# A change to a kernel

A Trainium2 kernel in raw Bass. Each change is traced through the code before it is run; then its result is given, and at the end why.

## The inputs

From the reference program:

~~~python
kernel_name = 'mk_gnn_preln_d2_gnn_r32_62fa8a'
~~~

The reference program's inputs, by name, type and shape:

~~~text
x: float32 [1250, 128]
src: int32 [20000]
dst: int32 [20000]
edge_attr_4: float32 [20000, 4]
L0_gnn_W: float32 [128, 128]
L0_gnn_b_W: float32 [128]
L0_gnn_a_src: float32 [128]
L0_gnn_a_dst: float32 [128]
L0_gnn_a_b: float32 [1]
L0_gnn_res_W: float32 [128, 128]
L0_gnn_res_b: float32 [128]
L0_gnn_Wi: float32 [384, 128]
L0_gnn_Wh_g: float32 [384, 128]
L0_gnn_bi: float32 [384]
L0_gnn_bh: float32 [384]
L1_gnn_W_edge: float32 [4, 128, 128]
L1_gnn_b_edge: float32 [4, 128]
L1_gnn_W_ih: float32 [384, 128]
L1_gnn_W_hh: float32 [384, 128]
L1_gnn_b_ih: float32 [384]
L1_gnn_b_hh: float32 [384]
~~~

## The kernel

This version passes the check below. Parts that the changes do not touch are left out, as marked.

~~~python
from contextlib import ExitStack
from collections import namedtuple
import numpy as np
import concourse.bass as bass
from concourse import mybir
ALU = mybir.AluOpType
ACT = mybir.ActivationFunctionType
AX = mybir.AxisListType
F32 = mybir.dt.float32
F16 = mybir.dt.float16
BF16 = mybir.dt.bfloat16
F8 = mybir.dt.float8e4
I32 = mybir.dt.int32
U16 = mybir.dt.uint16
P = 128
N = 1250
E = 20000
TYPES = 4
STEPS = 4
NT = -(-N // P)
NP = NT * P
LAST = N - (NT - 1) * P
ET = -(-E // P)
EFULL = E // P
EREST = E - EFULL * P
GROUP = 6
LANE_PARTS = 3
SIXTH = 10923
WIN = 64
NW = NP // WIN
ETP = -(-ET // GROUP) * GROUP
assert all((n * SIXTH) >> 16 == n // GROUP for n in range(2 * P))
SLOTS = NW * ETP
CELLS = NT * WIN
HALF = CELLS // 2
# ... lines 36 to 38 left out
SPLIT = 4096.0
# ... lines 40 to 43 left out
EPS = 1e-5
# ... lines 45 to 47 left out
W_GAT, W_RES, W_GI, W_GH, W_EDGE, W_IH, W_HH, NWT = 0, 1, 2, 5, 8, 12, 15, 18
B_W, A_SRC, A_DST, B_RES, B_GI, B_GH, B_IH, B_HH, B_EDGE, NB = 0, 1, 2, 3, 4, 7, 10, 13, 16, 20
def build(nc, x, src, dst, attr, W, b_W, a_src, a_dst, a_b, res_W, res_b, Wi, Wh_g, bi, bh,
          W_edge, b_edge, W_ih, W_hh, b_ih, b_hh, out):
    with ExitStack() as ctx:
        def sb(name, shape, dt):
            return ctx.enter_context(nc.sbuf_tensor(name, shape, dt))
# ... lines 55 to 60 left out
        ident = sb("ident", [P, P], F32)
        diff = sb("diff", [P, P], F32)
        ones = sb("ones", [P, P], F32)
        iota = sb("iota", [P, CELLS], F16)
        iota_w = sb("iota_w", [P, NW], F32)
        base_w = sb("base_w", [P, NW], F32)
        row_up = sb("row_up", [P, 2], F32)
# ... lines 68 to 74 stand in the diff
        a_rows = sb("a_rows", [P, P], F32)
        far = sb("far", [P, 1], F32)
        store = sb("store", [P, ETP * P], BF16)
        used = [0]
        def carve(shape, dt, size):
            lo, n = used[0], size * int(np.prod(shape))
# ... lines 81 to 92 left out
        best = carve([2, P], F32, 4)
# ... lines 94 to 110 left out
        win_hi = sb("win_hi", [P, 2], F32)
        below = sb("below", [P, 2, NW], F32)
        above = sb("above", [P, 2, NW], F32)
# ... lines 114 to 122 stand in the diff
        packed = sb("packed", [P, NT * P], U16)
        wide = sb("wide", [P, NT * P + (TYPES + 1) * ETP], F32)
        pair_sum = sb("pair_sum", [P, NT * P], U16)
# ... lines 126 to 132 left out
        deg = sb("deg", [TYPES, NP], F32)
        absent = sb("absent", [P, NT * P], F32)
        masked = absent
        s_rows = sb("s_rows", [P, NT * P], F32)
# ... lines 137 to 143 left out
        denom_r = sb("denom_r", [P, 1], F32)
        s_dst = sb("s_dst", [P, NT], F32)
        ab_col = sb("ab_col", [P, 1], F32)
# ... lines 147 to 157 stand in the diff
        rstd = sb("rstd", [P, NT], F32)
        nmr = sb("nmr", [P, NT], F32)
        count32 = wide[:, 0:NT * P]
# ... lines 161 to 169 left out
        wn = sb("wn", [P, NWT, P], F32)
        wT = sb("wT", [P, NWT, P], F32)
        brow = sb("brow", [NB, P], F32)
        bcol = sb("bcol", [P, NB], F32)
        gb = sb("gb", [P, 2, 4], F32)
        bedge = sb("bedge", [TYPES, P], F32)
        outn = wn[:, 0:NT]
        big = ps("big", [P, 4, 512])
        small = ps("small", [P, 4, 512])
        psA, psB, psC, psD = (small[:, q] for q in range(4))
        smallf = small[:].rearrange("p b c -> p (b c)")
        bigf = big[:].rearrange("p b c -> p (b c)")
        L = sems("ld_", "attr src dst x w0 w1 w2 w3 w4 w5 w6 bias ab bedge out")
# ... lines 183 to 189 stand in the diff
        T = sems("t_", "ps hi lo init init_lo")
        X = sems("x_", "ps sum stats hT_ps hT")
        F = sems("f_", "ps out")
        V = sems("v_", "total total_ps verdict general")
        Z = sems("z_", "weights cells slot pair window counts sums kept biased zero nodes nodes_sb taken")
        block = ctx.enter_context(nc.Block())
        def fwin(f):
            return f.rearrange("p (i d) -> p i d", i=NT)
        def there(n):
# ... lines 199 to 208 stand in the diff
            return (n * 2 + half) * ETP + k * GROUP + u
        def cell_banks(layer, q):
            if layer == 1:
                return psC, psD
            return ((big[:, 2], big[:, 3]), (psB, psC))[q]
# ... lines 214 to 220 stand in the diff
            sp.wait_ge(C.pads, 4)
            for v, t, s in ((dst, dst_r, L.dst), (src, src_r, L.src)):
                sp.dma_start(t[:, 0], v[0:P * P].rearrange("(k e) -> k e", e=P)).then_inc(s, 16)
# ... lines 224 to 226 left out
            sp.dma_start(attr_r[:, 0], attr[0:P * P].rearrange("(k e) t -> k e t", e=P)).then_inc(L.attr, 16)
            sp.dma_start(attr_r[0:rest, 1], attr[P * P:EFULL * P].rearrange("(k e) t -> k e t", e=P)
                         ).then_inc(L.attr, 16)
            sp.dma_start(attr_r[rest:rest + 1, 1, 0:EREST],
                         attr[EFULL * P:E].rearrange("(k e) t -> k e t", k=1)).then_inc(L.attr, 16)
            sp.dma_start(xn[:, 0:NT - 1], x[0:(NT - 1) * P].rearrange("(i p) d -> p i d", p=P)).then_inc(L.x, 16)
            sp.dma_start(xn[0:LAST, NT - 1], x[(NT - 1) * P:N]).then_inc(L.x, 16)
            for c in range(NCH):
# ... lines 235 to 238 left out
                else:
                    sp.dma_start(out[c * CH:c * CH + P], outn[:, 2 * c]).then_inc(L.out, 16)
                    sp.dma_start(out[c * CH + P:N], outn[0:LAST, 2 * c + 1]).then_inc(L.out, 16)
            sp.wait_ge(L.out, 16 * (NCH + 1))
        @block.gpsimd
        def _(pool):
            g = nc.gpsimd
            g.memset(dst_r, PAD_DST).then_inc(C.pads, 1)
            g.memset(src_r[:, 1], 0).then_inc(C.pads, 1)
            g.memset(attr_r[:, 1], 0.0).then_inc(C.pads, 1)
            g.memset(xn[:, NT - 1], 0.0).then_inc(C.pads, 1)
            kw = dict(allow_small_or_imprecise_dtypes=True)
            g.iota(diff[:], pattern=[[1, P]], base=0, channel_multiplier=-1, **kw).then_inc(C.iota, 1)
            g.iota(iota_w[:], pattern=[[1, NW]], base=0, channel_multiplier=0, **kw).then_inc(C.iota, 1)
            g.iota(base_w[:], pattern=[[CELLS, NW]], base=0, channel_multiplier=0, **kw).then_inc(C.iota, 1)
# ... lines 254 to 262 stand in the diff
            g.memset(Wh[:, :, P:P + 1], 1.0).then_inc(C.const, 1)
            g.memset(pick[:], 0.0).then_inc(C.pool0, 1)
# ... lines 265 to 284 stand in the diff
                    last = g.tensor_tensor(cell_w[:, half], fields[:, 2],
                                           base_w[:, bass.ds(2 * J + half, 1)].to_broadcast([P, ETP]), ALU.subtract)
                last.then_inc(Z.cells, 1)
# ... lines 288 to 299 left out
        def _(act):
# ... lines 301 to 318 left out
            def layernorm_relu(r, tiles=range(NT)):
                act.wait_ge(S0.norm, r + 1)
                for i in tiles:
                    last = a.activation(hn[:, i], xn[:, i], ACT.Relu, bias=nmr[:, i:i + 1],
                                        scale=rstd[:, i:i + 1])
# ... lines 324 to 347 left out
            def exponentials(n):
                act.wait_ge(K.shift, n + 1)
                if later(n):
                    act.wait_ge(K.probT, n)
                a.activation(exp_a[:], masked[:], ACT.Exp, bias=shift_col[:, 0:1])
                a.activation(exp_b[:], masked[:], ACT.Exp, bias=shift_col[:, 1:2], scale=SLOPE).then_inc(K.exps, 1)
            def probs_out(n):
                act.wait_ge(K.probT, n + 1)
                if later(n):
                    act.wait_ge(K.agg, n)
                a.copy(probT[:], smallf[:, 0:NP]).then_inc(K.probsb, 1)
            def attn_out(n, J):
                act.wait_ge(K.recip, n + 1)
                a.activation(attn[:, bass.ds(J, 1)].rearrange("p a d -> p (a d)"), psD[:, 0:P], ACT.Copy,
# ... lines 362 to 368 stand in the diff
                if there(J - 3):
                    probs_out(J - 3)
                if there(J - 4):
                    attn_out(J - 4, J - 4)
                if there(J - 2):
                    exponentials(J - 2)
                if there(J):
                    evac(J, 0)
                if there(J - 1):
# ... lines 378 to 415 stand in the diff
                if not first:
                    act.wait_ge(G.ee, g - 1)
                a.activation(rz[:, q, 0], bank_rz[:, 0:CH], ACT.Tanh, bias=gb[:, layer, 0:1], scale=0.5)
                a.activation(rz[:, q, 1], bank_rz[:, CH:2 * CH], ACT.Tanh, bias=gb[:, layer, 1:2], scale=0.5)
                a.activation(hnb[:, q], bank_n[:, CH:2 * CH], ACT.Identity, bias=gb[:, layer, 3:4],
                             scale=0.5).then_inc(G.rz, 1)
# ... lines 422 to 426 left out
            def first_cells(after_first):
                cell_gates(0, 0, 0, True)
                after_first()
                for c in range(NCH):
                    if c + 1 < NCH:
                        cell_gates(0, c + 1, (c + 1) % 2, c == 0)
                    cell_new(c, c % 2, c < 2)
            def slow_counts(n):
                act.wait_ge(Z.window, 2 * n + 3)
                o = count32.rearrange("p (i d) -> p i d", i=NT)
                for half in range(2):
                    last = a.copy(o[:, :, half * WIN:(half + 1) * WIN].rearrange("p (b i) d -> p b i d", b=2),
                                  big[:, 2 * half:2 * half + 2, 0:HALF].rearrange("p b (i d) -> p b i d", d=WIN))
                last.then_inc(Z.counts, 1)
# ... lines 441 to 446 stand in the diff
                    slow_counts(J)
                    absences(NT + J)
                    counts_out(NT + J)
                    exponentials(NT + J)
                    probs_out(NT + J)
# ... lines 452 to 458 stand in the diff
                a.activation(h16[0][:, tiles, 0], hn[:, tiles], ACT.Copy, scale=SPLIT).then_inc(T.init, 1)
            act.wait_ge(X.hT_ps, 1)
            a.copy(hT[:], smallf[:, 0:NP]).then_inc(X.hT, 1)
            def b_out(s, c, parity):
# ... lines 463 to 465 left out
                a.activation(Bs[:, q].rearrange("p (q t) n -> p q (t n)", q=2), big[:, 2 * q:2 * q + 2],
                             ACT.Copy, scale=UNIT / SPLIT).then_inc(G.B_sb, 1)
            def split_hi(s, c, k, parity):
                act.wait_ge(T.ps, NCH * s + k + 1)
                a.activation(h16[parity][:, 2 * c:2 * c + 2, 0],
                             psB[:, 0:CH].rearrange("p (i d) -> p i d", d=P), ACT.Copy,
                             scale=SPLIT).then_inc(T.hi, 1)
# ... lines 473 to 507 left out
        def _(dve):
            v = nc.vector
            n = [0]
            def link(ins):
                n[0] += 1
                ins.then_inc(S0.chain, 1)
                dve.wait_ge(S0.chain, n[0])
# ... lines 515 to 529 left out
            v.tensor_tensor(ranks[:, :, 1], below[:], row_down[:].unsqueeze(2).to_broadcast([P, 2, NW]),
                            ALU.mult).then_inc(S0.ranks, 1)
            dve.wait_ge(L.src, 48)
            v.tensor_scalar(tmp_i[:, 2], src_r, 7, 6, ALU.logical_shift_right, ALU.logical_shift_left)
            link(v.tensor_scalar(tmp_i[:, 3], src_r, P - 1, None, ALU.bitwise_and))
# ... lines 535 to 540 stand in the diff
                last = v.tensor_tensor(notb[:, t], attr_r[:, :, :, t], best, ALU.is_lt)
            link(last)
            link(v.tensor_tensor(notb[:, 1], notb[:, 1], notb[:, 0], ALU.mult))
            link(v.tensor_tensor(notb[:, 2], notb[:, 2], notb[:, 1], ALU.mult))
            link(v.tensor_scalar(fields_r[:, 1], notb[:, 0], float(BASE - 1), 1.0, ALU.mult, ALU.add))
            link(v.scalar_tensor_tensor(fields_r[:, 1], notb[:, 1], float(BASE ** 2 - BASE), fields_r[:, 1],
# ... lines 547 to 566 stand in the diff
            link(last)
# ... lines 568 to 591 stand in the diff
                dve.sem_inc(K.taken, 1)
                with dve.Fori(0, tiles, GROUP) as k:
# ... lines 594 to 615 left out
            def row_max(n, J):
# ... lines 617 to 631 left out
                v.scalar_tensor_tensor(shift_col[:, 1:2], sd, SLOPE, lmax_col[:], ALU.mult,
                                       ALU.subtract).then_inc(K.shift, 1)
            def weigh(n):
                dve.wait_ge(K.exps, n + 1)
                v.tensor_tensor(exp_a[:], exp_a[:], exp_b[:], ALU.max).then_inc(K.larger, 1)
                dve.wait_ge(K.larger, n + 1)
                dve.wait_ge(K.counted, n + 1)
                v.tensor_tensor(exp_a[:], exp_a[:], count[:], ALU.mult).then_inc(K.probs, 1)
            def reciprocals(n):
                dve.wait_ge(K.agg, n + 1)
                v.tensor_scalar(denom[:], psD[:, P:P + 1], 1e-30, None, ALU.max).then_inc(K.denom, 1)
                dve.wait_ge(K.denom, n + 1)
                if later(n):
                    dve.wait_ge(K.attn, n)
                v.reciprocal(denom_r[:], denom[:]).then_inc(K.recip, 1)
            def turn(J):
                if there(J):
# ... lines 649 to 668 stand in the diff
            v.tensor_reduce(total[:, 1:2], excess_sum[:], AX.X, ALU.add).then_inc(V.total, 1)
            dve.wait_ge(V.total_ps, 1)
            v.tensor_scalar(verdict[:, 0:1], big[0:1, 0, 0:1], float(E), None, ALU.not_equal)
# ... lines 672 to 678 stand in the diff
                    dve.wait_ge(G.vv, g)
                v.scalar_tensor_tensor(uu, rz[:, q, 0], 1.0, hnb[:, q], ALU.add, ALU.mult).then_inc(G.uu, 1)
# ... lines 681 to 683 left out
                v.scalar_tensor_tensor(vv[:, q], cell_banks(layer, q)[1][:, 0:CH], gb[:, layer, 2:3], uu,
                                       ALU.add, ALU.add).then_inc(G.vv, 1)
            def cell_back(c, g, q):
                dve.wait_ge(G.n, g + 1)
                cs = slice(c * CH, (c + 1) * CH)
                v.tensor_tensor(dd, hT[:, cs], nn[:, q], ALU.subtract).then_inc(G.dd, 1)
# ... lines 690 to 707 left out
            def first_cells(after_first):
                for c in range(NCH):
                    cell_front(0, c, c % 2, c < 2)
                    if c == 0:
                        after_first()
                    if c + 2 < NCH:
                        attention_in(c + 2)
                    if c > 0:
                        cell_back(c - 1, c - 1, (c - 1) % 2)
                    if c > 1:
                        layer_sum(c - 2)
                cell_back(NCH - 1, NCH - 1, (NCH - 1) % 2)
                layer_sum(NCH - 2)
                layer_sum(NCH - 1)
            def slow_hots(n, kind):
                dve.wait_ge(Z.cells, n + 1)
                dve.sem_inc(Z.taken, 1)
                for half in range(2):
                    with dve.Fori(0, ETP // GROUP) as k:
                        for u in range(GROUP):
                            dve.wait_ge(Z.slot, slow_edges(n, half, k, u) + 1)
# ... lines 729 to 731 left out
                            v.tensor_scalar(lane_slot[:, u], iota[:, 0:P],
                                            fields[:, 0, bass.ds(GROUP * k + u, 1)], None,
                                            ALU.is_equal).then_inc(Z.pair, 1)
# ... lines 735 to 742 stand in the diff
                v.memset(by_type[:, TYPES * ETP:], 1.0).then_inc(Z.weights, 1)
                dve.wait_ge(Z.weights, 1)
# ... lines 745 to 748 left out
                    reciprocals(NT + J)
                attention_in(0)
# ... lines 751 to 756 stand in the diff
            dve.wait_ge(X.stats, NCH)
# ... lines 758 to 763 stand in the diff
            for k, tiles in enumerate((slice(0, EARLY), slice(EARLY, NT))):
                dve.wait_ge(T.init, k + 1)
                v.scalar_tensor_tensor(h16[0][:, tiles, 1], hn[:, tiles], SPLIT, h16[0][:, tiles, 0], ALU.mult,
                                       ALU.subtract).then_inc(T.init_lo, 1)
            dve.wait_ge(X.hT, 1)
            dve.wait_ge(S0.bias2, 1)
            def split_lo(s, c, k, parity):
                dve.wait_ge(T.hi, NCH * s + k + 1)
                v.scalar_tensor_tensor(h16[parity][:, 2 * c:2 * c + 2, 1],
                                       psB[:, 0:CH].rearrange("p (i d) -> p i d", d=P), SPLIT,
                                       h16[parity][:, 2 * c:2 * c + 2, 0], ALU.mult,
                                       ALU.subtract).then_inc(T.lo, 1)
# ... lines 776 to 818 left out
            for c in range(NCH):
                dve.wait_ge(F.ps, c + 1)
                v.tensor_tensor(outn[:, 2 * c:2 * c + 2], xn[:, 2 * c:2 * c + 2],
                                (psB, psC)[c % 2][:, 0:CH].rearrange("p (i d) -> p i d", d=P),
                                ALU.add).then_inc(F.out, 1)
        @block.tensor
        def _(pe):
            t_ = nc.tensor
            mm = t_.matmul
            pe.wait_ge(C.ident, 1)
            pe.wait_ge(S0.ranks, 1)
            for b in range(2):
# ... lines 831 to 877 stand in the diff
                for b in range(2):
                    mm(big[:, 2 * half + b, 0:HALF], zero16[:, 0:P], zero16[:], start=True, stop=False,
                       skip_group_check=True)
                first, tiles, ahead = tiles_of
                with pe.Fori(0, tiles, GROUP) as k:
                    tile = nc.s_assert_within(first + k, 0, ETP - GROUP, skip_runtime_bounds_check_because=
                                              "first is a tile of edges, and the groups from it on end within ETP")
                    before = pe.snap(ahead + k)
                    for u in range(0, GROUP, 2):
                        pe.wait_ge(K.pair, before + u + 2)
                        for slot in (u, u + 1):
                            for b in range(2):
                                last = mm(big[:, 2 * half + b, 0:HALF],
                                          lane_hot[:, bass.ds(tile + slot, 1)].rearrange("p a l -> p (a l)"),
                                          cell_hot[:, slot, b * HALF:(b + 1) * HALF],
# ... lines 893 to 905 stand in the diff
                                  stop=(b == 1), skip_group_check=True)
                last.then_inc(K.countT, 1)
            def prob_turn(n, counted):
                pe.wait_ge(K.probs, n + 1)
                pe.wait_ge(K.absent, counted)
                pe.wait_ge(K.counted, counted)
                for i in range(NT):
                    last = t_.transpose(smallf[:, i * P:(i + 1) * P], exp_a[:, i * P:(i + 1) * P], ident[:])
                last.then_inc(K.probT, 1)
            def aggregate(n):
                pe.wait_ge(K.probsb, n + 1)
                if later(n):
                    pe.wait_ge(K.attn, n)
                for i in range(NT):
                    last = mm(psD[:, 0:P + 1], probT[:, i * P:(i + 1) * P], Wh[:, i], start=(i == 0),
# ... lines 921 to 978 stand in the diff
                bank_rz, bank_n = cell_banks(layer, q)
                r, z, nx, nh = bank_rz[:, 0:CH], bank_rz[:, CH:2 * CH], bank_n[:, 0:CH], bank_n[:, CH:2 * CH]
# ... lines 981 to 991 left out
            def residual(c):
# ... lines 993 to 995 left out
                mm(big[:, c % 2, 0:CH], wT[:, W_RES], hT[:, c * CH:(c + 1) * CH], start=True, stop=False,
                   skip_group_check=True)
                for i in range(2):
                    last = mm(big[:, c % 2, i * P:(i + 1) * P], attn[:, 2 * c + i], ident[:], start=False, stop=(i == 1),
                              skip_group_check=True)
                last.then_inc(G.a_ps, 1)
            def nodes_turn(c):
                pe.wait_ge(G.h, c + 1)
                if c >= 2:
                    pe.wait_ge(X.sum, c - 1)
                for i in range(2):
# ... lines 1007 to 1027 stand in the diff
                    for b in range(2):
                        mm(big[:, 2 * half + b, 0:HALF], zero16[:, 0:P], zero16[:], start=True, stop=False,
                           skip_group_check=True)
                    with pe.Fori(0, ETP // GROUP) as k:
                        for u in range(GROUP):
                            pe.wait_ge(Z.pair, slow_edges(n, half, k, u) + 1)
# ... lines 1034 to 1041 left out
                    last.then_inc(Z.window, 1)
            def slow_count_turn(n, J):
                pe.wait_ge(Z.counts, J + 2)
                pe.wait_ge(K.probsb, n)
                for i in range(NT):
                    last = t_.transpose(smallf[:, i * P:(i + 1) * P], count32[:, i * P:(i + 1) * P], ident[:])
                last.then_inc(K.countT, 1)
# ... lines 1049 to 1057 stand in the diff
                pe.sem_inc(Z.biased, 1)
                with pe.Fori(0, NT) as J:
                    slow_window(J)
                    slow_count_turn(NT + J, J)
# ... lines 1062 to 1072 stand in the diff
            for lo, hi in spans():
                last = mm(bigf[:, lo:hi], bedge[:], deg[:, lo:hi], start=True, stop=True)
            last.then_inc(S0.bias2_ps, 1)
            pe.wait_ge(X.sum, NCH)
# ... lines 1077 to 1080 left out
            last.then_inc(X.hT_ps, 1)
            pe.wait_ge(S0.bias2, 1)
# ... lines 1083 to 1210 left out
~~~

## The check

Each version is built for the chip and then run in the instruction-level simulator with its race detector on. The run must end, and the outputs must be finite and agree with the reference within bounds. A version can fail by a data race, a semaphore race, a deadlock, NaN or inf, wrong values, a read of memory that it has not written, or a refusal by the build. The simulator fills memory that was never written with NaN and refuses most reads of bytes that still belong to an earlier tile.

## Change 1, to the kernel above

~~~diff
--- before.py
+++ after.py
@@ -68,7 +68,6 @@
         row_down = sb("row_down", [P, 2], F32)
         zero16 = sb("zero16", [P, HALF], BF16)
         pick = sb("pick", [P, TYPES, TYPES], F16)
-        eps = sb("eps", [P, NT], F32)
         power = sb("power", [P, NT], F32)
         few = sb("few", [P, 1], F32)
         ident16 = sb("ident16", [P, P], F16)
@@ -114,9 +113,8 @@
         ranks = sb("ranks", [P, 2, 2, NW], F32)
         best40 = sb("best40", [2 * NW, 1], F32)
         rg_i = sb("rg_i", [1, 2, NW], I32)
-        rg_f = sb("rg_f", [1, 3, NW], F32)
-        one_row = sb("one_row", [1, NW], F32)
-        table = sb("table", [1, 3, NW], I32)
+        rg_f = sb("rg_f", [1, 2, NW], F32)
+        table = sb("table", [1, NW], I32)
         fields = sb("fields", [P, 3, ETP], F32)
         cell_w = sb("cell_w", [P, 2, ETP], F32)
         cell_hot = sb("cell_hot", [P, GROUP, CELLS], BF16)
@@ -147,11 +145,14 @@
         xn = sb("xn", [P, NT, P], F32)
         hn = sb("hn", [P, NT, P], F32)
         hT = sb("hT", [P, NP], F32)
-        WhT = sb("WhT", [P, NP], F32)
+        probT = sb("probT", [P, NP], F32)
+        w_gat = sb("w_gat", [P, P + 1], F32)
+        b_cols = sb("b_cols", [P, P], F32)
+        proj = sb("proj", [P, 4], F32)
+        dst_bias = sb("dst_bias", [P, 1], F32)
         Wh = sb("Wh", [P, NT, P + 1], F32)
         attn = sb("attn", [P, NT, P], F32)
-        probT = WhT
-        biasT = WhT
+        biasT = probT
         stats = sb("stats", [P, NT, 6], F32)
         mv = sb("mv", [P, NT, 2], F32)
         var_e = sb("var_e", [P, NT], F32)
@@ -183,7 +184,7 @@
         C = sems("c_", "iota pads const ident ident16 pool0 free")
         S0 = sems("s0_", "chain rows ranks ranks_T best best_T table fields_T fields "
                   "w_T w_sb bias_sb hn stats var rstd norm lanes "
-                  "h_T h_sb WhT_ps WhT Wh_T Wh a_rows s_ps s_rows s_dst bias2_ps bias2")
+                  "h_T h_sb b_cols proj_ps proj folded Wh_ps Wh s_ps s_rows s_dst bias2_ps bias2")
         K = sems("k_", "cellw taken pair slot window evac digits conv countT absent counted excess rowmax logit "
                  "lmax shift exps larger probs probT probsb agg denom recip attn deg degsb")
         G = sems("g_", "B_ps B_sb a_ps aS gates rz uu vv n dd ee h turn")
@@ -199,10 +200,10 @@
             return not isinstance(n, int) or 0 <= n < NT
         def later(n, k=1):
             return not isinstance(n, int) or n >= k
-        def edge_tiles(eng, j):
-            return (eng.value_load(table[0:1, 0, j:j + 1]),
-                    eng.value_load(table[0:1, 1, j:j + 1]),
-                    eng.value_load(table[0:1, 2, j:j + 1], min_val=0, max_val=SLOTS))
+        def edge_tiles(eng, j, ahead):
+            word = eng.value_load(table[0:1, j:j + 1], min_val=0, max_val=256 * (ETP + 1))
+            first, tiles = eng.snap(word & 255), eng.snap(word >> 8)
+            return (first, tiles, ahead), eng.snap(ahead + tiles)
         def slow_tile(s, J, t):
             return NT + (s * NT + J) * TYPES + t
         def slow_edges(n, half, k, u):
@@ -214,7 +215,7 @@
         def nodes_bank(c):
             return (psA, psD)[c % 2][:, 0:CH]
         def degree_bank(n):
-            return big[0:TYPES, 2 + n // 4 % 2]
+            return big[0:TYPES, (2, 1, 0)[(n + 2) // 4]]
         @block.sync
         def _(sp):
             rest = EFULL - P
@@ -254,9 +255,7 @@
             g.iota(row_up[:], pattern=[[P, 2]], base=1, channel_multiplier=1, **kw).then_inc(C.iota, 1)
             g.iota(row_down[:], pattern=[[-P, 2]], base=2 * P, channel_multiplier=-1, **kw).then_inc(C.iota, 1)
             g.iota(iota[:], pattern=[[1, CELLS]], base=0, channel_multiplier=0, **kw).then_inc(C.iota, 1)
-            g.memset(one_row[:], 1.0).then_inc(C.const, 1)
             g.memset(zero16[:], 0.0).then_inc(C.const, 1)
-            g.memset(eps[:], EPS).then_inc(C.const, 1)
             g.memset(power[:], -0.5).then_inc(C.const, 1)
             g.memset(few[:], 1.0 - BASE).then_inc(C.const, 1)
             g.memset(ones[:], 1.0).then_inc(C.const, 1)
@@ -265,20 +264,10 @@
             pool.wait_ge(C.pool0, 1)
             for t in range(TYPES):
                 g.memset(pick[:, t, t:t + 1], UNIT).then_inc(C.const, 1)
-            def window_cells(j, half):
-                if later(j, 2):
-                    pool.wait_ge(K.window, j - 1)
-                g.tensor_tensor(cell_w[:, half], fields[:, 2],
-                                base_w[:, bass.ds(j, 1)].to_broadcast([P, ETP]), ALU.subtract).then_inc(K.cellw, 1)
             def norm_scale(r):
-                pool.wait_ge(S0.stats, r + 1)
-                g.tensor_tensor(var_e[:], mv[:, :, 1], eps[:], ALU.add).then_inc(S0.var, 1)
                 pool.wait_ge(S0.var, r + 1)
                 g.tensor_tensor(rstd[:], var_e[:], power[:], ALU.pow).then_inc(S0.rstd, 1)
             norm_scale(0)
-            pool.wait_ge(S0.fields, 2)
-            for j in range(NW):
-                window_cells(j, j % 2)
             def slow_cells(n, J):
                 pool.wait_ge(Z.window, 2 * n + 1)
                 for half in range(2):
@@ -362,7 +351,7 @@
                              scale=denom_r[:, 0:1]).then_inc(K.attn, 1)
             def degrees(lo, hi):
                 act.wait_ge(K.deg, hi)
-                a.copy(deg[:, lo * P:hi * P], degree_bank(lo)[:, 0:(hi - lo) * P]).then_inc(K.degsb, 1)
+                a.copy(deg[:, lo * P:hi * P], degree_bank(lo)[:, (lo + 2) % 4 * P:(lo + 2) % 4 * P + (hi - lo) * P]).then_inc(K.degsb, 1)
             def turn(J):
                 if there(J - 1):
                     evac(J - 1, 1)
@@ -378,38 +367,40 @@
                     absences(J - 1)
                     counts_out(J - 1, count_sum[:, J - 1:J])
                     excesses(J - 1)
-            def weights(k):
+            act.wait_ge(S0.w_T, 1)
+            a.copy(w_gat[:, 0:P], psA[:, 0:P])
+            a.copy(wT[:, W_RES], psA[:, P:2 * P]).then_inc(S0.w_sb, 1)
+            a.copy(bcol[:], psA[:, 2 * P:2 * P + NB]).then_inc(S0.bias_sb, 1)
+            act.wait_ge(C.const, 5 + TYPES)
+            act.wait_ge(S0.bias_sb, 1)
+            a.activation(b_cols[:], ones[:], ACT.Copy, scale=bcol[:, B_W:B_W + 1]).then_inc(S0.b_cols, 1)
+            act.wait_ge(S0.proj_ps, 1)
+            a.copy(proj[:], psA[:, 0:4]).then_inc(S0.proj, 1)
+            act.wait_ge(S0.proj, 1)
+            act.wait_ge(L.ab, 16)
+            a.copy(w_gat[:, P:P + 1], proj[:, 1:2])
+            a.activation(dst_bias[:], proj[:, 3:4], ACT.Identity, bias=ab_col[:, 0:1])
+            a.activation(a_rows[:], ones[:], ACT.Copy, scale=proj[:, 0:1]).then_inc(S0.folded, 1)
+            for k in range(4):
                 act.wait_ge(S0.w_T, 2 + k)
-                a.copy(wT[:, 2 + 4 * k:6 + 4 * k], big[:, k % 2].rearrange("p (m o) -> p m o", o=P)
-                       ).then_inc(S0.w_sb, 1)
-            act.wait_ge(S0.w_T, 1)
-            a.copy(wT[:, 0:2], psD[:, 0:2 * P].rearrange("p (m o) -> p m o", o=P)).then_inc(S0.w_sb, 1)
-            a.copy(bcol[:], psD[:, 2 * P:2 * P + NB]).then_inc(S0.bias_sb, 1)
+                a.copy(wT[:, 2 + 4 * k:6 + 4 * k], big[:, k].rearrange("p (m o) -> p m o", o=P)).then_inc(S0.w_sb, 1)
             layernorm_relu(0)
             act.wait_ge(S0.h_T, 1)
             a.copy(hT[:], smallf[:, 0:NP]).then_inc(S0.h_sb, 1)
-            act.wait_ge(S0.WhT_ps, 1)
-            act.wait_ge(S0.bias_sb, 1)
-            a.activation(WhT[:], smallf[:, 0:NP], ACT.Identity, bias=bcol[:, B_W:B_W + 1]).then_inc(S0.WhT, 1)
-            act.wait_ge(C.const, 7 + TYPES)
-            a.activation(a_rows[:], ones[:], ACT.Copy, scale=bcol[:, A_SRC:A_SRC + 1]).then_inc(S0.a_rows, 1)
+            act.wait_ge(S0.Wh_ps, 1)
+            act.wait_ge(S0.folded, 1)
+            tiles3 = small[:, 0:3, 0:3 * (P + 1)].rearrange("p b (i o) -> p b i o", o=P + 1)
+            a.copy(Wh[:, 0:9, 0:P].rearrange("p (b i) o -> p b i o", b=3), tiles3[:, :, :, 0:P])
+            a.copy(Wh[:, 9, 0:P], psD[:, 0:P]).then_inc(S0.Wh, 1)
+            a.activation(s_dst[:, 0:9].rearrange("p (b i) -> p b i", b=3), tiles3[:, :, :, P], ACT.Identity,
+                         bias=dst_bias[:, 0:1])
+            a.activation(s_dst[:, 9:10], psD[:, P:P + 1], ACT.Identity, bias=dst_bias[:, 0:1]).then_inc(S0.s_dst, 1)
+            turn(0)
             act.wait_ge(S0.s_ps, 1)
-            act.wait_ge(L.ab, 16)
-            a.copy(s_rows[:], smallf[:, 0:NP]).then_inc(S0.s_rows, 1)
-            a.activation(s_dst[:], psD[:, 0:NT], ACT.Identity, bias=ab_col[:, 0:1]).then_inc(S0.s_dst, 1)
-            act.wait_ge(S0.Wh_T, 1)
-            a.copy(Wh[:, :, 0:P], smallf[:, 0:NP].rearrange("p (i o) -> p i o", o=P)).then_inc(S0.Wh, 1)
-            for J in range(NT + 1):
+            a.activation(s_rows[:], smallf[:, 0:NP], ACT.Identity, bias=proj[:, 2:3]).then_inc(S0.s_rows, 1)
+            for J in range(1, NT + 2):
                 turn(J)
-            weights(0)
-            weights(1)
-            degrees(0, 4)
-            turn(NT + 1)
-            weights(2)
-            weights(3)
-            degrees(4, 8)
-            turn(NT + 2)
-            degrees(8, 10)
+            degrees(0, 2)
             def cell_gates(layer, g, q, first=False):
                 bank_rz, bank_n = cell_banks(layer, q)
                 act.wait_ge(G.gates, g + 1)
@@ -441,6 +432,7 @@
             act.wait_ge(V.general, 1)
             flag = act.value_load(general[0:1, 0:1], min_val=0, max_val=1)
             with act.If(flag):
+                turn(NT + 2)
                 attn_out(NT - 1, NT - 1)
                 act.wait_ge(Z.weights, 1)
                 with act.Fori(0, NT) as J:
@@ -452,7 +444,10 @@
                     attn_out(NT + J, J)
                 first_cells(lambda: None)
             with act.If(1 - flag):
+                turn(NT + 2)
                 first_cells(lambda: attn_out(NT - 1, NT - 1))
+            degrees(2, 6)
+            degrees(6, 10)
             for k, tiles in enumerate((slice(0, EARLY), slice(EARLY, NT))):
                 layernorm_relu(1, range(tiles.start, tiles.stop))
                 act.wait_ge(S0.hn, 2 + k)
@@ -535,6 +530,8 @@
             v.tensor_copy(fields_r[:, 0], tmp_i[:, 3])
             link(v.tensor_tensor(tmp_i[:, 1], tmp_i[:, 1], tmp_i[:, 2], ALU.bitwise_or))
             v.scalar_tensor_tensor(fields_r[:, 2], win_r, float(CELLS), tmp_i[:, 1], ALU.mult, ALU.add)
+            dve.wait_ge(S0.ranks_T, 1)
+            v.tensor_reduce(best40[:], psA[0:2 * NW, 0:2 * P], AX.X, ALU.max).then_inc(S0.best, 1)
             dve.wait_ge(L.attr, 48)
             link(v.tensor_reduce(best, attr_r, AX.X, ALU.max))
             for t in range(3):
@@ -547,20 +544,6 @@
                                         ALU.mult, ALU.add))
             v.scalar_tensor_tensor(fields_r[:, 1], notb[:, 2], float(BASE ** 3 - BASE ** 2), fields_r[:, 1],
                                    ALU.mult, ALU.add).then_inc(S0.rows, 1)
-            dve.wait_ge(S0.ranks_T, 1)
-            v.tensor_reduce(best40[:], psA[0:2 * NW, 0:2 * P], AX.X, ALU.max).then_inc(S0.best, 1)
-            dve.wait_ge(S0.best_T, 1)
-            dve.wait_ge(C.const, 7 + TYPES)
-            up, down = psB[0:1, 0:NW], psB[0:1, NW:2 * NW]
-            link(v.tensor_scalar(rg_f[:, 1], down, -1.0, 2.0 * P, ALU.mult, ALU.add))
-            link(v.tensor_tensor(rg_f[:, 0], rg_f[:, 1], up, ALU.min))
-            link(v.tensor_tensor(rg_f[:, 1], up, rg_f[:, 0], ALU.subtract))
-            link(v.tensor_scalar(rg_i[:, 0], rg_f[:, 1], GROUP - 1.0, float(SIXTH), ALU.add, ALU.mult))
-            link(v.tensor_scalar(rg_i[:, 1], rg_i[:, 0], 16, None, ALU.logical_shift_right))
-            link(v.tensor_scalar(rg_f[:, 1], rg_i[:, 1], 1.0, float(GROUP), ALU.max, ALU.mult))
-            link(v.tensor_tensor_scan(rg_f[:, 2], one_row[:], rg_f[:, 1], 0.0, ALU.mult, ALU.add))
-            link(v.tensor_tensor(rg_f[:, 2], rg_f[:, 2], rg_f[:, 1], ALU.subtract))
-            v.tensor_copy(table[:], rg_f[:]).then_inc(S0.table, 1)
             dve.wait_ge(L.x, 32)
             for i in range(NT):
                 last = v.bn_stats(stats[:, i], xn[:, i])
@@ -568,24 +551,42 @@
             for i in range(NT):
                 last = v.bn_aggr(mv[:, i], stats[:, i])
             last.then_inc(S0.stats, 1)
+            def variances(r):
+                dve.wait_ge(S0.stats, r + 1)
+                v.tensor_scalar(var_e[:], mv[:, :, 1], EPS, None, ALU.add).then_inc(S0.var, 1)
             def layernorm(r):
                 dve.wait_ge(S0.rstd, r + 1)
                 v.scalar_tensor_tensor(nmr[:], mv[:, :, 0], -1.0, rstd[:], ALU.mult, ALU.mult).then_inc(S0.norm, 1)
+            def window_cells(j, half):
+                v.tensor_scalar(cell_w[:, half], fields[:, 2], -float(CELLS * j), None, ALU.add).then_inc(K.cellw, 1)
+            variances(0)
+            dve.wait_ge(S0.best_T, 1)
+            dve.wait_ge(C.const, 5 + TYPES)
+            up, down = psB[0:1, 0:NW], psB[0:1, NW:2 * NW]
+            link(v.tensor_scalar(rg_f[:, 1], down, -1.0, 2.0 * P, ALU.mult, ALU.add))
+            link(v.tensor_tensor(rg_f[:, 0], rg_f[:, 1], up, ALU.min))
+            link(v.tensor_tensor(rg_f[:, 1], up, rg_f[:, 0], ALU.subtract))
+            link(v.tensor_scalar(rg_i[:, 0], rg_f[:, 1], GROUP - 1.0, float(SIXTH), ALU.add, ALU.mult))
+            link(v.tensor_scalar(rg_i[:, 1], rg_i[:, 0], 16, None, ALU.logical_shift_right))
+            link(v.tensor_scalar(rg_f[:, 1], rg_i[:, 1], 1.0, 256.0 * GROUP, ALU.max, ALU.mult))
+            v.tensor_tensor(table[:], rg_f[:, 1], rg_f[:, 0], ALU.add).then_inc(S0.table, 1)
             dve.wait_ge(S0.fields, 2)
+            window_cells(0, 0)
+            window_cells(1, 1)
+            layernorm(0)
             part = ETP // LANE_PARTS
             for k in range(0, ETP, part):
                 v.tensor_tensor(lane_hot[:, k:k + part],
                                 iota[:, 0:P].unsqueeze(1).to_broadcast([P, part, P]),
                                 fields[:, 0, k:k + part].unsqueeze(2).to_broadcast([P, part, P]),
                                 ALU.is_equal).then_inc(S0.lanes, 1)
-                if k == 0:
-                    layernorm(0)
-            dve.wait_ge(S0.bias_sb, 1)
-            for l, (gi, gh) in enumerate(((B_GI, B_GH), (B_IH, B_HH))):
-                link(v.tensor_tensor(gb[:, l, 0:2], bcol[:, gi:gi + 2], bcol[:, gh:gh + 2], ALU.add))
-                v.tensor_scalar(gb[:, l, 0:2], gb[:, l, 0:2], 0.5, None, ALU.mult)
-                v.tensor_copy(gb[:, l, 2:3], bcol[:, gi + 2:gi + 3])
-                link(v.tensor_scalar(gb[:, l, 3:4], bcol[:, gh + 2:gh + 3], 0.5, None, ALU.mult))
+            def gate_biases():
+                dve.wait_ge(S0.bias_sb, 1)
+                for l, (gi, gh) in enumerate(((B_GI, B_GH), (B_IH, B_HH))):
+                    link(v.tensor_tensor(gb[:, l, 0:2], bcol[:, gi:gi + 2], bcol[:, gh:gh + 2], ALU.add))
+                    v.tensor_scalar(gb[:, l, 0:2], gb[:, l, 0:2], 0.5, None, ALU.mult)
+                    v.tensor_copy(gb[:, l, 2:3], bcol[:, gi + 2:gi + 3])
+                    link(v.tensor_scalar(gb[:, l, 3:4], bcol[:, gh + 2:gh + 3], 0.5, None, ALU.mult))
             def one_hots(j, half, tiles_of):
                 first, tiles, ahead = tiles_of
                 dve.wait_ge(K.cellw, j + 1)
@@ -649,20 +650,28 @@
                     one_hots(2 * J, 0, ranges[2 * J])
                 if there(J - 1):
                     read_digits(J - 1)
+                if there(J + 1):
+                    window_cells(2 * J + 2, 0)
+                if there(J - 2):
+                    weigh(J - 2)
                 for j in (2 * J + 1, 2 * J + 2):
                     if j < NW:
-                        ranges[j] = edge_tiles(dve, j)
-                if there(J - 2):
-                    weigh(J - 2)
+                        ranges[j], ahead[0] = edge_tiles(dve, j, ahead[0])
                 if there(J):
                     one_hots(2 * J + 1, 1, ranges[2 * J + 1])
+                if there(J + 1):
+                    window_cells(2 * J + 3, 1)
                 if there(J - 1):
                     row_max(J - 1, J - 1)
                 if there(J - 3):
                     reciprocals(J - 3)
-            ranges = {0: edge_tiles(dve, 0)}
+            ranges, ahead = {}, [0]
+            dve.wait_ge(S0.table, 1)
+            ranges[0], ahead[0] = edge_tiles(dve, 0, 0)
             for J in range(NT + 1):
                 turn(J)
+                if J == 0:
+                    gate_biases()
             dve.wait_ge(K.counted, NT)
             dve.wait_ge(K.excess, NT)
             v.tensor_reduce(total[:, 0:1], count_sum[:], AX.X, ALU.add)
@@ -672,7 +681,6 @@
             v.tensor_scalar(verdict[:, 1:2], big[0:1, 0, 1:2], 0.0, None, ALU.is_gt).then_inc(V.verdict, 1)
             dve.wait_ge(V.verdict, 1)
             v.tensor_tensor(general[:], verdict[:, 0:1], verdict[:, 1:2], ALU.max).then_inc(V.general, 1)
-            turn(NT + 1)
             def cell_front(layer, g, q, first=False):
                 dve.wait_ge(G.rz, g + 1)
                 if later(g):
@@ -735,8 +743,8 @@
             dve.wait_ge(V.general, 1)
             flag = dve.value_load(general[0:1, 0:1], min_val=0, max_val=1)
             with dve.If(flag):
+                turn(NT + 1)
                 turn(NT + 2)
-                dve.wait_ge(K.deg, NT)
                 for t in range(TYPES):
                     v.tensor_scalar(by_type[:, t * ETP:(t + 1) * ETP], fields[:, 1], float(BASE ** t), None,
                                     ALU.is_equal)
@@ -751,6 +759,7 @@
                 attention_in(1)
                 first_cells(lambda: None)
             with dve.If(1 - flag):
+                turn(NT + 1)
                 attention_in(0)
                 attention_in(1)
                 first_cells(lambda: turn(NT + 2))
@@ -758,6 +767,7 @@
             for i in range(NT):
                 last = v.bn_aggr(mv[:, i], stats[:, i])
             last.then_inc(S0.stats, 1)
+            variances(1)
             layernorm(1)
             dve.wait_ge(S0.bias2_ps, 1)
             v.tensor_copy(biasT[:], bigf[:, 0:NP]).then_inc(S0.bias2, 1)
@@ -831,47 +841,54 @@
                 last = t_.transpose(psA[0:2 * NW, b * P:(b + 1) * P],
                                     ranks[:, b].rearrange("p u w -> p (u w)"), ident[:])
             last.then_inc(S0.ranks_T, 1)
+            pe.wait_ge(S0.best, 1)
+            t_.transpose(psB[0:1, 0:2 * NW], best40[:], ident[0:2 * NW, 0:2 * NW]).then_inc(S0.best_T, 1)
             pe.wait_ge(S0.rows, 1)
             for f in range(3):
                 for b in range(2):
                     o = (psC, psC, psD)[f][:, (f % 2) * 2 * P + b * P:(f % 2) * 2 * P + (b + 1) * P]
                     last = t_.transpose(o, fields_r[:, f, b], ident[:])
             last.then_inc(S0.fields_T, 1)
-            pe.wait_ge(S0.best, 1)
-            t_.transpose(psB[0:1, 0:2 * NW], best40[:], ident[0:2 * NW, 0:2 * NW]).then_inc(S0.best_T, 1)
             def spans():
                 for lo in range(0, NP, 512):
                     yield lo, min(NP, lo + 512)
-            pe.wait_ge(S0.table, 1)
-            pe.wait_ge(S0.fields, 2)
             pe.wait_ge(L.bias, 16 * 9)
             pe.wait_ge(L.w0, 16)
             pe.wait_ge(L.w1, 16)
             for m in range(2):
-                t_.transpose(psD[:, m * P:(m + 1) * P], wn[:, m], ident[:])
-            t_.transpose(psD[:, 2 * P:2 * P + NB], brow[:], ident[0:NB, 0:NB]).then_inc(S0.w_T, 1)
+                t_.transpose(psA[:, m * P:(m + 1) * P], wn[:, m], ident[:])
+            t_.transpose(psA[:, 2 * P:2 * P + NB], brow[:], ident[0:NB, 0:NB]).then_inc(S0.w_T, 1)
+            for s in (L.w2, L.w3, L.w4, L.w5, L.w6):
+                pe.wait_ge(s, 16)
+            for k in range(4):
+                for m in range(4):
+                    last = t_.transpose(big[:, k, m * P:(m + 1) * P], wn[:, 2 + 4 * k + m], ident[:])
+                last.then_inc(S0.w_T, 1)
+            pe.wait_ge(S0.bias_sb, 1)
+            pe.wait_ge(S0.b_cols, 1)
+            mm(psA[:, 0:2], wn[:, W_GAT], bcol[:, A_SRC:A_DST + 1], start=True, stop=True, skip_group_check=True)
+            mm(psA[:, 2:4], b_cols[:], bcol[:, A_SRC:A_DST + 1], start=True, stop=True,
+               skip_group_check=True).then_inc(S0.proj_ps, 1)
+            pe.wait_ge(S0.table, 1)
+            pe.wait_ge(S0.fields, 2)
+            pe.wait_ge(S0.proj, 1)
             pe.wait_ge(S0.hn, 1)
             for i in range(NT):
                 last = t_.transpose(smallf[:, i * P:(i + 1) * P], hn[:, i], ident[:])
             last.then_inc(S0.h_T, 1)
             pe.wait_ge(S0.h_sb, 1)
-            pe.wait_ge(S0.w_sb, 1)
-            for lo, hi in spans():
-                last = mm(smallf[:, lo:hi], wT[:, W_GAT], hT[:, lo:hi], start=True, stop=True)
-            last.then_inc(S0.WhT_ps, 1)
-            pe.wait_ge(S0.WhT, 1)
-            pe.wait_ge(S0.bias_sb, 1)
+            pe.wait_ge(S0.folded, 1)
             for i in range(NT):
-                mm(psD[:, i:i + 1], WhT[:, i * P:(i + 1) * P], bcol[:, A_DST:A_DST + 1], start=True, stop=True,
-                   skip_group_check=True)
-            pe.wait_ge(S0.a_rows, 1)
-            for lo, hi in spans():
-                last = mm(smallf[:, lo:hi], a_rows[:], WhT[:, lo:hi], start=True, stop=True)
-            last.then_inc(S0.s_ps, 1)
-            pe.wait_ge(S0.s_rows, 1)
-            for i in range(NT):
-                last = t_.transpose(smallf[:, i * P:(i + 1) * P], WhT[:, i * P:(i + 1) * P], ident[:])
-            last.then_inc(S0.Wh_T, 1)
+                o = small[:, i // 3, i % 3 * (P + 1):(i % 3 + 1) * (P + 1)]
+                mm(o, hT[:, i * P:(i + 1) * P], w_gat[:], start=True, stop=False, skip_group_check=True)
+                last = mm(o[:, 0:P], ones[0:1, :], brow[B_W:B_W + 1], start=False, stop=True, skip_group_check=True)
+            last.then_inc(S0.Wh_ps, 1)
+            def score_rows():
+                pe.wait_ge(S0.Wh, 1)
+                pe.wait_ge(S0.s_dst, 1)
+                for lo, hi in spans():
+                    last = mm(smallf[:, lo:hi], a_rows[:], hT[:, lo:hi], start=True, stop=True)
+                last.then_inc(S0.s_ps, 1)
             def window(j, half, tiles_of):
                 if later(j, 2):
                     pe.wait_ge(K.evac, j - 1)
@@ -893,13 +910,15 @@
                                           start=False, stop=False, skip_group_check=True)
                         last.then_inc(K.slot, 2)
                 for b in range(2):
-                    last = mm(big[:, 2 * half + b, 0:HALF], zero16[:, 0:P], zero16[:], start=False, stop=True,
+                    last = mm(big[:, 2 * half + b, 0:2], zero16[:, 0:P], zero16[:, 0:2], start=False, stop=True,
                               skip_group_check=True)
                 last.then_inc(K.window, 1)
             def count_turn(n):
                 pe.wait_ge(K.conv, n + 1)
                 if n >= 2:
                     pe.wait_ge(K.probsb, n - 1)
+                else:
+                    pe.wait_ge(S0.s_rows, 1)
                 for i in range(NT):
                     for b in range(2):
                         last = mm(smallf[:, i * P:(i + 1) * P], pair_f8[:, i, :, b], ident16[:], start=(b == 0),
@@ -921,58 +940,44 @@
                               stop=(i == NT - 1), skip_group_check=True)
                 last.then_inc(K.agg, 1)
             def degrees(lo, hi):
-                pe.wait_ge(K.degsb, lo // 8)
                 for n in range(lo, hi):
                     for k in range(TYPES * NT):
                         t, i = k // NT, k % NT
-                        last = mm(degree_bank(n)[:, n % 4 * P:(n % 4 + 1) * P], pick[:, t],
+                        last = mm(degree_bank(n)[:, (n + 2) % 4 * P:(n + 2) % 4 * P + P], pick[:, t],
                                   A8[:, t % 2, i, n * P:(n + 1) * P, t // 2],
                                   start=(k == 0), stop=(k == TYPES * NT - 1), skip_group_check=True)
                     last.then_inc(K.deg, 1)
+            ahead = [0]
+            def next_window(j, half):
+                tiles_of, ahead[0] = edge_tiles(pe, j, ahead[0])
+                window(j, half, tiles_of)
             def turn(J):
                 if there(J):
-                    window(2 * J, 0, edge_tiles(pe, 2 * J))
+                    next_window(2 * J, 0)
+                if J == 0:
+                    score_rows()
                 if there(J - 1):
                     count_turn(J - 1)
                 if there(J - 3):
                     aggregate(J - 3)
                 if there(J):
-                    window(2 * J + 1, 1, edge_tiles(pe, 2 * J + 1))
+                    next_window(2 * J + 1, 1)
                 if there(J - 2):
                     prob_turn(J - 2, min(J, NT))
-            def weights(k):
-                if k >= 2:
-                    pe.wait_ge(S0.w_sb, k)
-                for m in range(4):
-                    last = t_.transpose(big[:, k % 2, m * P:(m + 1) * P], wn[:, 2 + 4 * k + m], ident[:])
-                last.then_inc(S0.w_T, 1)
             pe.wait_ge(S0.lanes, LANE_PARTS)
-            pe.wait_ge(C.const, 7 + TYPES)
-            pe.wait_ge(S0.Wh, 1)
-            pe.wait_ge(S0.s_dst, 1)
             pe.wait_ge(C.ident16, 1)
+            pe.wait_ge(S0.w_sb, 5)
             pe.sem_inc(K.slot, GROUP)
             for J in range(NT):
                 turn(J)
             pe.wait_ge(K.evac, NW)
-            for s in (L.w2, L.w3, L.w4, L.w5, L.w6):
-                pe.wait_ge(s, 16)
-            weights(0)
-            weights(1)
-            count_turn(NT - 1)
-            aggregate(NT - 3)
-            degrees(0, 4)
-            prob_turn(NT - 2, NT)
-            weights(2)
-            weights(3)
-            degrees(4, 8)
-            aggregate(NT - 2)
+            degrees(0, 1)
+            turn(NT)
             pe.wait_ge(V.total, 1)
-            pe.wait_ge(S0.w_sb, 4)
             mm(big[:, 0, 0:2], ones[:], total[:], start=True, stop=True,
                skip_group_check=True).then_inc(V.total_ps, 1)
-            prob_turn(NT - 1, NT)
-            degrees(8, 10)
+            aggregate(NT - 2)
+            degrees(1, 2)
             def gates(layer, c, g, q, back=0):
                 wx, wh = ((W_GI, W_GH), (W_IH, W_HH))[layer]
                 h = hT[:, c * CH:(c + 1) * CH]
@@ -1007,21 +1012,24 @@
                     last = t_.transpose(nodes_bank(c)[:, i * P:(i + 1) * P],
                                         hT[:, c * CH + i * P:c * CH + (i + 1) * P], ident[:])
                 last.then_inc(X.ps, 1)
-            def first_cells(after_first):
+            def first_cells(before_first, after_first):
                 residual(0)
                 residual(1)
-                pe.wait_ge(K.degsb, 3)
-                pe.wait_ge(K.probsb, NT)
+                before_first()
+                pe.wait_ge(K.degsb, 1)
                 for c in range(NCH):
                     gates(0, c, c, c % 2, back=2 * (c >= 2))
                     if c == 0:
                         after_first()
+                        pe.wait_ge(K.probsb, NT)
                     if c + 2 < NCH:
                         residual(c + 2)
                     if c >= 2:
                         nodes_turn(c - 2)
+                degrees(2, 3)
                 nodes_turn(NCH - 2)
                 nodes_turn(NCH - 1)
+                degrees(3, 10)
             def slow_window(n):
                 for half in range(2):
                     pe.wait_ge(Z.counts, n + 1)
@@ -1049,9 +1057,9 @@
             pe.wait_ge(V.general, 1)
             flag = pe.value_load(general[0:1, 0:1], min_val=0, max_val=1)
             with pe.If(flag):
+                turn(NT + 1)
                 aggregate(NT - 1)
-                pe.wait_ge(S0.w_sb, 5)
-                pe.wait_ge(K.degsb, 3)
+                pe.wait_ge(K.degsb, 1)
                 pe.sem_inc(Z.slot, GROUP)
                 pe.sem_inc(Z.window, 1)
                 pe.sem_inc(Z.counts, 1)
@@ -1062,11 +1070,11 @@
                     prob_turn(NT + J, NT + J + 1)
                     aggregate(NT + J)
                 pe.wait_ge(K.attn, 2 * NT)
-                first_cells(lambda: None)
+                first_cells(lambda: None, lambda: None)
             with pe.If(1 - flag):
-                pe.wait_ge(S0.w_sb, 5)
-                first_cells(lambda: aggregate(NT - 1))
+                first_cells(lambda: prob_turn(NT - 1, NT), lambda: aggregate(NT - 1))
             pe.wait_ge(L.bedge, 16)
+            pe.wait_ge(K.degsb, 3)
             pe.wait_ge(G.aS, NCH)
             pe.wait_ge(G.rz, NCH)
             pe.wait_ge(G.vv, NCH)
~~~

### Trace

1. Hunks in order.
- Buffers: `eps`, `one_row` and `WhT` go; `rg_f` and `table` shrink; `probT`, `w_gat`, `b_cols`, `proj`, `dst_bias` arrive; `biasT` becomes `probT`.
- Semaphores: S0 names change.
- `edge_tiles` unpacks one word; `degree_bank` becomes banks 2, 1, 0.
- Pool: two constants, the cell windows and the variance add leave it.
- ACT: weights come early, scores come from folded projections, degree copies are 2+4+4 blocks of 128 columns.
- DVE: packed table, `variances`, `window_cells`, later `turn(NT+1)`.
- PE: transposes move to psA and big banks 0-3, Wh is computed directly, `score_rows` is added, a stop matmul covers 2 columns, degrees are split.

2. Does the C.const count match? Increments left are zero16, power, few, ones and the Wh column, 5, plus 4 for pick, so `5+TYPES` is exact. PE lost its own wait but uses zero16, ones and pick. PE waits `S0.b_cols`, which ACT raises after its C.const wait, so all three are ordered before PE's first use.

3. Early PSUM. ranks_T fills psA; DVE reduces it and raises `S0.best`. PE waits for it, writes best_T in psB, fields_T in psC and psD, then w_T in psA. DVE reads only psB at that time and ACT psC/psD, so no bank is shared. h_T overwrites all of small after table 1, fields 2 and proj 1. Those cover psB's reader, psC/psD's readers and psA's reader.

4. psA reuse by proj. ACT copies psA three times, the last raising `bias_sb`; PE waits for it and for `b_cols`. `mm(psA[:, 0:2], wn[:, W_GAT], bcol...)` gives W^T a_src and W^T a_dst. `b_cols` gives b·a_src and b·a_dst in columns 2 and 3. The second start clears bits, not data, as the Trainium skill's PSUM page states, so columns 0:2 survive.

5. Wh. Tile i goes to bank i//3 at i%3*129: i=0 at 0, i=2 ends at 387, i=9 in psD at 0:129. `ones[0:1]` against `brow[0:1]` adds the bias to 128 columns with start=False in the same bank before the next tile starts. Column 128 is h·W^T a_dst, and ACT adds dst_bias = b·a_dst + a_b. s_rows is a_rows^T hT plus proj[:,2]. The algebra equals the former. `folded` covers w_gat, dst_bias and a_rows.

6. score_rows: does it overwrite unread Wh? It waits Wh and s_dst. Does ACT hang? ACT runs `turn(0)`, needing K.window 1, which PE issues before score_rows; then s_ps. count_turn(0) and (1) wait s_rows 1 before writing small. No cycle, and the later readers of s_rows and s_dst sit behind countT.

7. big banks. The transposes fill 0-3; ACT copies each, w_sb reaching 1+4=5. PE waits 5 before window 0. Closed.

8. Table. tiles*256+first: tiles is a multiple of 6 up to 162, first up to 156, so at most 41628, under the declared 256*163=41728. `& 255` and `>> 8` restore both. The factor `256.0 * GROUP` turns groups into tiles*256. All values are exact in fp32. The running sum 0, tiles0, tiles0+tiles1 equals the old exclusive scan, since DVE loads j = 0; 1, 2; 3, 4; ..., 19 and PE 0 to 19. Both wait S0.table first. Whether the builder accepts the bit expressions in `snap` is not shown; nothing printed refuses them.

9. window_cells on DVE. 0 and 1 come first, then 2J+2 after one_hots(2J) and 2J+3 after one_hots(2J+1), last 18 and 19 at J=8. cellw counts j+1 in order, and one_hots waits j+1. The overwritten half was read by earlier DVE instructions in the same FIFO queue, and the write-to-read side has its semaphore. `-CELLS*j` equals the former subtraction of base_w.

10. Norm. variances waits stats, pool waits var, layernorm waits rstd. For r=1, var_e's former reader finished before rstd 1. Closed.

11. Is the shorter stop matmul a problem for the columns it misses? It adds zeros and skips the group check. `residual` likewise stops only on its second 128 columns and is accepted.

12. Degrees. n=0,1 use bank 2 at 256 and 384; n=2..5 bank 1 at 0..384; n=6..9 bank 0. ACT's slices start at 256, 0, 0 for lo 0, 2, 6, matching. degrees(0,1) follows K.evac 20, freeing bank 2; its A8 columns belong to windows 0 and 1, whose conv was waited in count_turn(0). gates into bank 2 wait degsb 1. The verdict matmul uses bank 0 while ACT reads bank 2.

13. degrees(2,3) writes bank 1 after nodes_turn(2), so after G.h 3. DVE issues attention_in(3) and (4) before cell_back(2), so residual data in banks 1 and 0 have been consumed, if attention_in is their reader; its body is left out. ACT reads bank 1 only after deg 6, when PE writes bank 0, and bank 0 after deg 10. bias2 waits degsb 3. A8 must outlive layer 0; its declaration and other users are left out.

14. Tail deadlock. PE turn(10): conv 10, agg 8, probs 9 from DVE turn(10). ACT turn(11): probsb 9, attn 8, exps 10. DVE verdict needs ACT turn(10), and PE total follows; aggregate(8) needs probsb 9 and attn 8, both in ACT turn(11). Then degrees(1,2) lets ACT's degrees(0,2) go. In the fast branch DVE turn(11) gives probs 10 and recip 9; PE prob_turn(9); ACT turn(12) gives probsb 10, attn 9; PE gates 0 and aggregate(9); DVE turn(12) recip 10; ACT attn_out(9). No cycle. prob_turn(9) overwrites small after aggregate(8)'s probsb 9. gates 1 in psB/psC wait probsb NT.

15. In the slow branch `K.deg, NT` is no longer waited, necessarily so, since degrees now come later. Whether slow buffers alias A8 is left out, and the branch runs only for flagged inputs.

16. Space: 516+512+16+4 added, about 360 removed, with probT taking WhT's place; growth is well under 1 KiB.

17. Weighing: no fault follows from the printed lines. The riskiest access is the late degree matmul into banks 1 and 0; G.h 3 closes it before and `K.degsb, 3` after. The forecast is a pass, with remaining doubt in the left-out lines and the builder's register handling.

Verdict before the run: it passes the check (chance of passing: 82 in 100).

### Result

The version failed with a data race.

~~~text
RaceCondition: Single-core race (core 0)
WRITE(cell_w) without proper synchronization with prior op READ(cell_w) which is DVE instruction #93, but this WRITE is only synchronized with DVE instructions through #92.
Prior Instruction I-1173 : DVE TensorScalarPtr out=[dt.bfloat16@cell_hot_set:[[3840, 128], [1, 640]]] in=[dt.float16@iota_set:[[640, 128], [1, 640]], dt.float32@cell_w_set:R[DVE_tmp_1180][[324, 128], [1, 1]], dt.float32@fields_set:R[DVE_tmp_1186][[486, 128], [1, 1]]] op0=AluOpType.is_equal reverse0=False op1=AluOpType.mult reverse1=False apply_transpose=False is_tensor_scalar_addr=False is_scalar_tensor_tensor=False is_tensor_tensor_scan=False negate_second_output=False 
Current Instruction I-1263 : DVE TensorScalarPtr out=[dt.float32@cell_w_set:[[324, 128], [1, 162]]] in=[dt.float32@fields_set+324:[[486, 128], [1, 162]], -1280] op0=AluOpType.add reverse0=False op1=AluOpType.bypass reverse1=False apply_transpose=False is_tensor_scalar_addr=False is_scalar_tensor_tensor=False is_tensor_tensor_scan=False negate_second_output=False  update:S[k_cellw]++1
~~~

## Trying a fix

The current instruction adds -1280 to `fields[:, 2]`. `CELLS` is 640, so it is `window_cells(2, 0)`. The prior one, DVE instruction #93, is the `is_equal` of `one_hots(0, 0, ...)`, reading half 0 of `cell_w`; the write is synchronized only through #92. In `turn(0)` the write follows that read with no wait between that covers the read, and DVE program order does not cover it. The Pool version waited for `K.window` of `j - 1`; the change dropped that with the move. Every later `window_cells(2 * J + 2, 0)` and `window_cells(2 * J + 3, 1)` has the slip. A repair must order each write behind the readers of window j-2. `K.window` at j-1 does: PE raises it after its `K.pair` waits. One wait inside the function mends both calls.

~~~diff
--- before.py
+++ after.py
@@ -559,4 +559,6 @@
                 v.scalar_tensor_tensor(nmr[:], mv[:, :, 0], -1.0, rstd[:], ALU.mult, ALU.mult).then_inc(S0.norm, 1)
             def window_cells(j, half):
+                if later(j, 2):
+                    dve.wait_ge(K.window, j - 1)
                 v.tensor_scalar(cell_w[:, half], fields[:, 2], -float(CELLS * j), None, ALU.add).then_inc(K.cellw, 1)
             variances(0)
~~~

The wait carries DVE's own reads back through PE, the chain that ordered the Pool write before. Counts run from 1 to 18 and all come from PE. The new risk is a cycle: DVE now stops until the window just fed is done. That window needs its pairs, already issued, and evacuations that the printed order places behind earlier DVE work, so none is seen. A second race hidden behind this one remains possible, likely around the late degrees. Chance of passing: 76 in 100.

The patched version passed the check.

The pass confirms the wait; the patched version was not run on a chip. The loop body of `one_hots` and the body of `evac` are left out, so the link from the last `cell_w` read to `K.pair`, and the lack of a cycle, rest on the run. It cures the fault with more order than needed: DVE now waits for PE's matmuls, not only for its own reads. "Every later" guesses: from `J` = 1 the left-out `read_digits(J - 1)` precedes `window_cells(2 * J + 2, 0)`. PE's flagged `turn(NT + 1)` still needs mending.

## Why change 1 failed

The rule that decides the case comes from the message: in this check, DVE program order alone does not order a write after an earlier read. Before the change, `pool.wait_ge(K.window, j - 1)` protected `cell_w`. Harm on a chip is unclear: the Trainium skill's TensorE page calls the VectorE queue strict FIFO, and the stale cases measured on its VectorE page are read-after-write, not this write-after-read.

The trace in hindsight. Step 9 went wrong. It closed the overwrite with "the overwritten half was read by earlier DVE instructions in the same FIFO queue", taking issue order as completion order. Other DVE pairs wait as well: `link` follows each increment with a wait, and `weigh` waits on `K.larger`.

Step 15 missed a second fault, in the flagged branch. PE had already run `aggregate(NT - 2)`, and `turn(NT + 1)` runs it again because `there(J - 3)` is `there(8)`. That adds a surplus `K.agg` increment, so `reciprocals(NT - 1)`, which waits for 10, can pass early, and the repeated matmuls rewrite `psD`, possibly while ACT still reads it. No run shows this, and the patched version still has it. There, `prob_turn(NT - 1, NT)` in place of PE's `turn(NT + 1)` would leave out the repeat. Step 14 followed only the fast branch past the verdict. Step 17's "no fault follows from the printed lines" falls with this, since both calls of `aggregate(NT - 2)` can be read from printed lines. Step 3 has a harmless slip: `h_T` does not overwrite "all of small", because `smallf[:, 0:NP]` is 1280 of its 2048 columns, ends inside psC and leaves psD alone.

To carry over. When a buffer's writer moves onto the engine that reads it, list the completion waits removed with the old writer. Before each overwrite, require a wait or an explicit drain that orders it after the last read has finished, directly or through another engine, since this checker does not accept DVE queue order.
